# Gated cross-attention, ternary feed-forward, self-attention and expert layers

A Trainium2 kernel in raw Bass, and a series of changes to it. Each change is traced through the code, then its result is given.

The kernel runs its phases as Python coroutines that `run` turns into one static instruction stream per engine, choosing the earliest modelled start and then the lowest priority number. Each step that `run` issues increments its engine's semaphore, or a DMA's own one by 16, and `need` issues a wait for each token that a step names and its engine has not yet waited for. Buffers are fixed ranges of one SBUF tensor `mem` and eight PSUM banks, many of them handed out through `Pool` slots whose `free` tokens guard reuse. Phase B quantises three weight matrices to ternary bf16 chunks and runs a gated feed-forward over 16 token tiles. Phases C to E do attention and experts with fp16 high and low halves, and reuse the memory of earlier phases.

## The inputs

The reference program's inputs, by name, type and shape:

~~~text
x: float32 [8, 256, 512]
ctx_2048: float32 [8, 256, 512]
g_xattn: float32 [2]
g_ffn: float32 [2]
L0_xattn_q_w: float32 [512, 512]
L0_xattn_q_b: float32 [512]
L0_xattn_k_w: float32 [512, 512]
L0_xattn_k_b: float32 [512]
L0_xattn_v_w: float32 [512, 512]
L0_xattn_v_b: float32 [512]
L0_xattn_k_img_w: float32 [512, 512]
L0_xattn_k_img_b: float32 [512]
L0_xattn_v_img_w: float32 [512, 512]
L0_xattn_v_img_b: float32 [512]
L0_xattn_o_w: float32 [512, 512]
L0_xattn_o_b: float32 [512]
L0_xattn_norm_q_w: float32 [512]
L0_xattn_norm_k_w: float32 [512]
L0_xattn_norm_k_img_w: float32 [512]
L0_ffn_w_gate: float32 [2048, 512]
L0_ffn_w_up: float32 [2048, 512]
L0_ffn_w_down: float32 [512, 2048]
L0_ffn_ln_weight: float32 [2048]
L1_xattn_Wq: float32 [512, 2048]
L1_xattn_Wk: float32 [512, 2048]
L1_xattn_Wv: float32 [512, 2048]
L1_xattn_Wo: float32 [2048, 512]
L1_ffn_ln1_w: float32 [512]
L1_ffn_ln2_w: float32 [512]
L1_ffn_kv_d_w: float32 [512, 128]
L1_ffn_q_d_w: float32 [512, 128]
L1_ffn_k_u_w: float32 [128, 256]
L1_ffn_v_u_w: float32 [128, 512]
L1_ffn_q_u_w: float32 [128, 256]
L1_ffn_rope_k_w: float32 [512, 256]
L1_ffn_rope_q_w: float32 [128, 256]
L1_ffn_o_w: float32 [512, 512]
L1_ffn_sh_gate: float32 [512, 256]
L1_ffn_sh_up: float32 [512, 256]
L1_ffn_sh_down: float32 [256, 512]
L1_ffn_r_gate: float32 [7, 512, 256]
L1_ffn_r_up: float32 [7, 512, 256]
L1_ffn_r_down: float32 [7, 256, 512]
L1_ffn_router_w: float32 [512, 7]
L1_ffn_router_b: float32 [7]
~~~

## The kernel

This version passes the check below. Parts that the changes do not touch are left out, as marked.

~~~python
from contextlib import ExitStack
import numpy as np
import concourse.bass as bass
from concourse import mybir
F32 = mybir.dt.float32
F16 = mybir.dt.float16
BF16 = mybir.dt.bfloat16
ALU = mybir.AluOpType
ACT = mybir.ActivationFunctionType
AX_X = mybir.AxisListType.X
P = 128
D = 512
T = 2048
NT = T // P
NP = 4
KB = 1024
MEM = 207 * KB
SA = 16.0
SW = 64.0
SAW = SA * SW
LN_EPS = 1e-5
RMS_EPS = 1e-6
MAGIC = 12582912.0
LN1024 = 6.931471805599453
NEG = -1e30
VERBOSE = False
class Line:
    def __init__(self, sem, step=1):
        self.sem, self.step, self.n, self.when = sem, step, 0, {}
    def mark(self, ins):
        self.n += self.step
        ins.then_inc(self.sem, self.step)
        return (self, self.n)
class Memory:
    def __init__(self, tensor, top=0):
        self.tensor, self.top = tensor, top
    def take(self, shape, dt, parts=P):
        size = {F32: 4, F16: 2, BF16: 2}[dt]
        n = 1
        for s in shape:
            n *= s
        off = self.top
        self.top += (n * size + 31) // 32 * 32
        assert self.top <= MEM, (self.top / KB, shape)
        ap = self.tensor[0:parts, off // 4:off // 4 + (n * size + 3) // 4]
        if dt != F32:
            ap = ap.bitcast(dt)
        if len(shape) == 1:
            return ap
        names = "abcdef"[:len(shape)]
        return ap.rearrange("p (%s) -> p %s" % (" ".join(names), " ".join(names)),
                            **{c: s for c, s in zip(names[1:], shape[1:])})
    def at(self, top):
        return Memory(self.tensor, top)
class Slot:
    def __init__(self, pool, i, ap):
        self.pool, self.i, self.ap, self.free = pool, i, ap, []
        self.name = f"{pool.name}{i}"
    def release(self, *tokens):
        self.free = list(tokens)
        self.pool.idle.append(self)
class Pool:
    def __init__(self, aps, name="", after=()):
        self.name = name
        self.size = len(aps)
        self.idle = [Slot(self, i, ap) for i, ap in enumerate(aps)]
        for s in self.idle:
            s.free = list(after)
class Core:
    def __init__(self, nc, ctx):
        self.nc, self.ctx = nc, ctx
        self.pe, self.dve, self.act, self.pool, self.sp = nc.tensor, nc.vector, nc.scalar, nc.gpsimd, nc.sync
        self.eng = {"pe": self.pe, "dve": self.dve, "act": self.act, "pool": self.pool, "sp": self.sp}
        self.mem = Memory(ctx.enter_context(nc.sbuf_tensor("mem", [P, MEM // 4], F32)))
        self.bank = [ctx.enter_context(nc.psum_tensor(f"bank{i}", [P, 512], F32))[:, :] for i in range(8)]
# ... lines 76 to 83 left out
    def line(self, name, step=1):
        if name not in self.lines:
            self.lines[name] = Line(self.ctx.enter_context(self.nc.semaphore(name)), step)
            self.lines[name].name = name
        return self.lines[name]
    def need(self, eng, tokens):
        for line, n in flat(tokens):
            if self.seen.get((eng, line), 0) < n:
                self.eng[eng].wait_ge(line.sem, n)
                self.seen[eng, line] = n
    def do(self, after, *choices):
        return ("do", after, choices)
    def dma(self, name, out, in_, after=()):
        wire = 128 * size(out) * (2 if out.dtype != F32 else 4) / 360.0
        return ("dma", after, (("sp", 650.0 if out.shape[0] < P else 475.0,
                                (name, 1100.0, wire, lambda: self.sp.dma_start(out, in_))),))
    def flip(self, name, out, in_, after=()):
        n = size(in_)
        return ("dma", after, (("sp", max(1175.0, 350 + 0.875 * n),
                                (name, 1275.0, 0.875 * n, lambda: self.sp.dma_start_transpose(out, in_))),))
    def spawn(self, gen, prio):
        self.count += 1
        self.threads.append([prio, self.count, gen, None])
        self.advance(self.threads[-1], None)
    def when(self, tokens):
        return max((line.when[n] for line, n in flat(tokens)), default=0.0)
    def advance(self, th, value):
        while True:
            try:
                r = th[3] = th[2].send(value)
            except StopIteration:
                th[3] = "done"
                return
            if isinstance(r, Pool):
                if not r.idle:
                    return
                value = r.idle.pop(0)
            elif r[0] in ("do", "dma"):
                return
            elif r in self.tok:
                value = self.tok[r]
            else:
                return
    def wake(self):
        again = True
        while again:
            again = False
            for th in sorted(self.threads, key=lambda x: (x[0], x[1])):
# ... lines 132 to 134 left out
                if isinstance(r, Pool):
                    if r.idle:
                        self.advance(th, r.idle.pop(0))
                        again = True
                elif r[0] not in ("do", "dma") and r in self.tok:
# ... lines 140 to 142 left out
    def run(self):
        while self.threads:
            self.wake()
            best = None
            for th in self.threads:
                r = th[3]
                if isinstance(r, Pool) or r[0] not in ("do", "dma"):
                    continue
                ready = self.when(r[1])
                end, start, ch = min(((max(self.now[ch[0]], ready) + ch[1] * (1 + PRICE[ch[0]]),
                                       max(self.now[ch[0]], ready), ch) for ch in r[2]), key=lambda x: x[0])
                key = (start, th[0], th[1])
                if best is None or key < best[0]:
                    best = (key, th, ch)
            if best is None:
                assert not self.threads, "no coroutine can go on: " + str(
                    sorted((th[0], r.name if isinstance(r := th[3], Pool) else r) for th in self.threads)[:40])
                return
            (start, _, _), th, (eng, cost, fn) = best
            self.need(eng, th[3][1])
            if th[3][0] == "dma":
                name, lead, wire, fn = fn
                self.wire = max(self.wire, start + lead) + wire
                line, late = self.line("d_" + name, 16), self.wire + 910.0 - start
            else:
                line, late = self.line(eng), cost + LATE[eng]
            ins = fn()
            t = line.mark(ins)
            if VERBOSE:
                LOG.append((ins, eng, start, cost, late, [(x[0].name, x[1]) for x in flat(th[3][1])], (line.name, t[1])))
            line.when[t[1]] = start + late
            self.now[eng] = start + cost
            self.busy[eng] += cost
            self.advance(th, t)
LOG = []
PRP = 5
NQS = 4
NCT = 4
ABUFS = (2, 2, 3)
PRICE = {"pe": 0.0, "dve": 1.0, "act": 0.5, "pool": 0.0, "sp": 0.0}
LATE = {"pe": 200.0, "dve": 130.0, "act": 145.0, "pool": 90.0}
def flat(tokens):
    for t in tokens:
        if t is None:
            continue
        if isinstance(t, list) or not isinstance(t[0], Line):
            yield from flat(t)
        else:
            yield t
def size(ap):
    n = 1
    for s in ap.shape[1:]:
        n *= s
    return n
def act(c, out, in_, func=ACT.Copy, psum=False, **kw):
    n = size(in_)
    cost = n * 0.833 + (52 if psum else 94) + sum(0.0 if isinstance(v, float) else 93.0 for v in kw.values())
    return ("act", cost, lambda: c.act.activation(out, in_, func, **kw))
def ts(c, out, in_, s1, s2, op0, op1=None, psum=False):
    n = size(in_)
    cost = n / (0.96 if psum else 1.92) + 69 + sum(60.0 for v in (s1, s2) if v is not None and not isinstance(v, float))
    if op1 is None:
        return ("dve", cost, lambda: c.dve.tensor_scalar(out, in_, s1, None, op0))
    return ("dve", cost, lambda: c.dve.tensor_scalar(out, in_, s1, s2, op0, op1))
def tt(c, out, a, b, op):
    return ("dve", size(out) / 0.96 + 69, lambda: c.dve.tensor_tensor(out, a, b, op))
def stt(c, out, in0, scalar, in1, op0, op1):
    return ("dve", size(out) / 0.96 + 69 + (0 if isinstance(scalar, float) else 60),
            lambda: c.dve.scalar_tensor_tensor(out=out, in0=in0, scalar=scalar, in1=in1, op0=op0, op1=op1))
def cp(c, out, in_, psum=False, fast=False):
    n = size(in_)
    return ("dve", n / (0.96 if psum else 3.84 if fast else 1.92) + 69, lambda: c.dve.tensor_copy(out, in_))
def reduce(c, out, in_, op, **kw):
    return ("dve", size(in_) / 0.96 + 69, lambda: c.dve.tensor_reduce(out, in_, AX_X, op, **kw))
def pts(c, out, in_, s1, s2, op0=ALU.mult, op1=ALU.mult):
    return ("pool", size(in_) * (0.832 if out.dtype != F32 else 1.0) + 162,
            lambda: c.pool.tensor_scalar(out, in_, s1, s2, op0, op1))
def ptt(c, out, a, b, op):
    n = size(out)
    cost = n * (1.887 if out.dtype != F32 else 2.1) + 147 if n > 16 else 150 + 200 * n if op == ALU.pow else 156
    return ("pool", cost, lambda: c.pool.tensor_tensor(out, a, b, op))
def mm(c, out, w, x, first=True, last=True):
    return ("pe", max(26.5, size(x) / 2.4), lambda: c.pe.matmul(out, w, x, start=first, stop=last))
def mm3(c, out, wh, wl, xh, xl, first=True, last=True):
    def go():
        c.pe.matmul(out, wh, xh, start=first, stop=False)
        c.pe.matmul(out, wh, xl, start=False, stop=False)
        return c.pe.matmul(out, wl, xh, start=False, stop=last)
    return ("pe", 3 * max(26.5, size(xh) / 2.4), go)
def tr(c, out, in_):
    return ("pe", 109.0, lambda: c.pe.transpose(out, in_, c.idf))
def several(*parts):
    def go():
        for p in parts:
            ins = p[2]()
        return ins
    return (parts[0][0], sum(p[1] for p in parts), go)
def halves(c, hi, lo, src, after):
    a = yield c.do(after, cp(c, hi, src), pts(c, hi, src, 1.0, 1.0), act(c, hi, src))
    return (yield c.do([a], tt(c, lo, src, hi, ALU.subtract), ptt(c, lo, src, hi, ALU.subtract)))
def psum_halves(c, hi, lo, ps, scale, after):
    s = isinstance(scale, float)
    a = yield c.do(after, act(c, hi, ps, ACT.Copy if s else ACT.Identity, psum=True, scale=scale))
    return (yield c.do([a], stt(c, lo, ps, scale, hi, ALU.mult, ALU.subtract)))
def load_halves(c, hi, lo, src, scale, after=()):
    s = yield c.stage
    v = s.ap[:, 0:size(src)]
    if len(src.shape) == 3:
        v = v.rearrange("p (n m) -> p n m", n=src.shape[1])
    t = yield c.dma(s.name, v, src, s.free)
    a = yield c.do([t, *after], pts(c, v, v, scale, 1.0), act(c, hi, v, scale=scale), ts(c, hi, v, scale, 1.0, ALU.mult, ALU.mult))
    if a[0] is c.lines["pool"]:
        a = yield from halves(c, hi, lo, v, [a])
    else:
        a = yield c.do([a], stt(c, lo, v, scale, hi, ALU.mult, ALU.subtract))
    s.release(a)
    return a
def move(src, dst, n):
    for _ in range(n):
        s = yield src
        t = Slot(dst, s.i, s.ap)
        t.name = s.name
        t.release(s.free)
def into(c, name, gen):
    c.tok[name] = yield from gen
def consts(c, dram):
    m = c.mem
    c.X = m.take([NT, D], F32)
    c.idf = m.take([P], F32)
# ... lines 272 to 280 left out
    c.lnr = m.take([NT], F32)
    c.small = Memory(m.tensor, m.top)
    c.small0 = m.top
    m.top += 3 * KB
    c.stage = Pool([m.take([512], F32) for _ in range(6)], "stage")
    t = yield c.do([], ("dve", 70, lambda: c.dve.memset(c.mhalf, -0.5)))
# ... lines 287 to 306 left out
class Attn32:
    def __init__(self, c, name, causal):
        self.c, self.name, self.causal = c, name, causal
        self.scale = 1.0 / (SA * SA * np.sqrt(32.0))
        self.blocks = [(0, 0), (1, 0), (1, 1)] if causal else [(0, 0), (0, 1), (1, 0), (1, 1)]
        self.nb = len(self.blocks)
    def take(self, m, kind):
        w = 128 * self.nb
        return m.take(*{"SK": ([2, 2, 16, 128], F16), "V": ([2, 2, 512], F16), "Pf": ([2 * w], F32),
                        "Ph": ([2, 2 * w], F16), "PT": ([2, 2 * self.nb, 128], F16), "OT": ([2, 2, 512], F16),
                        "nm": ([4], F32), "sums": ([32], F32)}[kind])
    def batch(self, b, vs, v, xf, G, mask=None):
# ... lines 319 to 321 left out
        for pair in range(8):
# ... lines 323 to 331 left out
            pr = 10 * b + 0.01 * pair
            pf = yield self.Pf
            parts = []
            for x in range(2):
# ... lines 336 to 354 left out
    def head(self, s, sk, h, stack, sums, mask, pf, x):
        c = self.c
        w = 128 * len(self.blocks)
        parts = []
        for qt in range(2):
            nk = 1 if self.causal and qt == 0 else 2
            out = s.ap[:, qt * 256:qt * 256 + nk * 128]
            parts.append(mm(c, out.rearrange("p (a b) -> p a b", a=nk), sk[0:96, 0, qt, h, :], sk[0:96, 1, 0:nk, h, :],
                            True, not self.causal))
            if self.causal:
# ... lines 365 to 434 left out
def phase_a(c, dram):
# ... lines 436 to 438 left out
    W = {k: m.take([4, 2, 512], F16) for k in "okvq"}
    r1 += 8 * KB
    CT = Pool([m.take([4, 2, 128], F16) for _ in range(NCT)], "aCT")
    XT = Pool([m.take([2, 4, 128], F16) for _ in range(3)], "aXT")
    QS = Pool([m.take([16, 128], F16) for _ in range(NQS)], "aQS")
# ... lines 444 to 459 left out
    G = Pool(c.bank[5:8], "aG")
# ... lines 461 to 463 left out
    def weights(kind):
        w = W[kind]
        keys = []
        for k in range(4):
            key = ("a", "W", kind, k)
            keys.append(key)
            c.spawn(into(c, key, load_halves(c, w[:, k, 0, :], w[:, k, 1, :], dram["A_" + kind][:, k, :], SW)), -5)
        ready = []
        for key in keys:
            ready.append((yield key))
        return ready
# ... lines 475 to 494 left out
    def pads():
        r = []
        for q in QS.idle:
            v = q.ap[:, :, 96:128]
            r.append((yield c.do([], ("pool", 300, lambda: c.pool.memset(v, 0.0)))))
            q.free = [r[-1]]
        tok["a", "pads"] = True
# ... lines 502 to 544 left out
    def ctx_tile(i):
        s = yield CT
        a = yield from load_halves(c, s.ap[:, :, 0, :], s.ap[:, :, 1, :], dram["ctxT"][i].rearrange("p (k t) -> p k t", k=4), SA, s.free)
        return s, a
    def x_tile(i):
# ... lines 550 to 562 left out
    def v_tile(i, ct, ready, vs):
        g, t = yield from project("v", lambda k, z: ct.ap[:, k, z, :], ready)
        a = yield from psum_halves(c, vs.ap[:, i % 2, 0, :], vs.ap[:, i % 2, 1, :], g.ap, 1.0 / SW, [t, vs.free])
        g.release(a)
        return t, a
# ... lines 568 to 578 left out
    def batch(b):
# ... lines 580 to 599 left out
        for tl in range(2):
            i = 2 * b + tl
            xt, ready = yield ("a", "xT", i)
            xts.append(xt)
            c.spawn(into(c, ("a", "q", i), normed("q", i, lambda k, z, xt=xt: xt.ap[:, z, k, :], ready)), pr)
        stack, v = [], []
        for tl in range(2):
# ... lines 607 to 617 left out
    def slots():
        for b in range(8):
            tok["a", "sk", b] = yield at.SK
# ... lines 621 to 626 left out
    def over_r1():
        r = []
        for i in (14, 15):
            for k in "kvq":
                r.append((yield ("a", k, i)))
        tok["a", "r1"] = r
    def over():
        for b in range(8):
            yield ("a", "x", b)
        tok["a", "over"] = [c.xready[14], c.xready[15], tok["a", "r1"]]
# ... lines 637 to 641 left out
def phase_b(c, dram, at, G, r1, xf):
    m = c.mem
    tok = c.tok
    lnw = c.mem.at(at.top + 16 * KB).take([2048], F32)
    m = c.small
    onesf = m.take([P], F32)
    sm = m.take([NT, 16], F32)
    part = m.take([3, 16], F32)
    mean = m.take([3, 3], F32)
    magic = m.take([1], F32)
    m = c.mem.at(r1)
    XN = [m.take([512], F32)]
    XQ = [m.take([512], BF16) for _ in range(2)]
    XT = [m.take([4, 128], BF16) for _ in range(2)]
    W = {k: m.take([4, 2048], BF16) for k in "gud"}
    Wd16 = W["d"].rearrange("p k (j n) -> p (k j) n", n=512)
    if VERBOSE:
        print("memory b", c.mem.top / KB)
    H = Pool([], "bH")
    def consts_b():
        tok["b", "onesf"] = yield c.do([], ("dve", 70, lambda: c.dve.memset(onesf, 1.0)))
        tok["b", "magic"] = yield c.do([], ("dve", 70, lambda: c.dve.memset(magic, MAGIC)))
        over = yield ("a", "over")
        tok["b", "lnw"] = yield c.dma("lnw", lnw, dram["B_lnw"].broadcast_to([P, 2048]), over)
    def chunk(k, j):
        return dram["B_" + k][:, j // 4, 512 * (j % 4):512 * (j % 4) + 512]
    def absolute(k, j):
        s = yield c.stage
        t = yield c.dma(s.name, s.ap, chunk(k, j), s.free)
        d = part[:, "gud".index(k), j:j + 1]
        a = yield c.do([t], act(c, s.ap, s.ap, ACT.Abs, accum_out=d),
                       reduce(c, d, s.ap, ALU.add, apply_absolute_value=True))
        s.release(a)
        return a
    def means():
        yield ("a", "x", 0)
        onesf_t = yield ("b", "onesf")
        for n, k in enumerate("gud"):
            r = []
            for j in range(0, 16, 2):
                for x in range(2):
                    c.spawn(into(c, ("b", "abs", k, j + x), absolute(k, j + x)), 88)
                for x in range(2):
                    r.append((yield ("b", "abs", k, j + x)))
            a = yield c.do(r, reduce(c, mean[:, n, 0:1], part[:, n], ALU.add))
            g = yield G
            a = yield c.do([a, onesf_t, g.free], mm(c, g.ap[:, 0:1], onesf, mean[:, n, 0:1]))
            a = yield c.do([a], ts(c, mean[:, n, 1:2], g.ap[:, 0:1], 1.0 / (2048 * 512), 1e-5, ALU.mult, ALU.max))
            g.release(a)
            tok["b", "mean", k] = yield c.do([a], ("dve", 70, lambda n=n: c.dve.reciprocal(mean[:, n, 2:3], mean[:, n, 1:2])))
    def ternary(k, j):
        n = "gud".index(k)
        over = yield ("a", "r1")
        tm = yield ("b", "mean", k)
        s = yield c.stage
        v = s.ap
        t = yield c.dma(s.name, v, chunk(k, j), s.free)
        inv = mean[:, n, 2:3]
        mg = yield ("b", "magic")
        a = yield c.do([t, tm, mg], ts(c, v, v, inv, MAGIC, ALU.mult, ALU.add), pts(c, v, v, inv, MAGIC, ALU.mult, ALU.add),
                       act(c, v, v, ACT.Identity, scale=inv, bias=magic))
        a = yield c.do([a], ts(c, v, v, MAGIC - 1.0, MAGIC + 1.0, ALU.max, ALU.min))
        d = W[k][:, j // 4, 512 * (j % 4):512 * (j % 4) + 512]
        a = yield c.do([a, over], ts(c, d, v, MAGIC, None, ALU.subtract), pts(c, d, v, -MAGIC, 1.0, ALU.add, ALU.mult))
        s.release(a)
        return a
    def weights():
        for k in "gud":
            yield ("b", "mean", k)
            yield ("a", "r1")
            for j in range(16):
                c.spawn(into(c, ("b", "W", k, j), ternary(k, j)), 81 if k != "d" else 93 )
                if j % 2:
                    yield ("b", "W", k, j - 1)
            r = []
            for j in range(16):
                r.append((yield ("b", "W", k, j)))
            tok["b", "W", k] = r
    def col(t, i):
        return sm[:, t, i:i + 1]
    AMX, INV, SX, DG, DU, SS, V, R, AMZ, YA, AM, IV, S, RS, DD, DQ = range(16)
    def tiny(c, after, out, in_, s1, s2, op0, op1):
        return c.do(after, ts(c, out, in_, s1, s2, op0, op1))
    def x_quant(t):
        ln = yield ("b", "ln", t // 2)
        over = yield ("a", "r1")
        tg = yield ("b", "mean", "g")
        tu = yield ("b", "mean", "u")
        xn = yield tok["b", "XN"]
        a = yield c.do([ln, xn.free], ts(c, xn.ap, c.X[:, t, :], c.lnmv[:, t, 0:1], c.lnr[:, t:t + 1], ALU.subtract, ALU.mult))
        a = yield c.do([a], reduce(c, col(t, AMX), xn.ap, ALU.max, apply_absolute_value=True))
        a = yield tiny(c, [a], col(t, AM), col(t, AMX), 1e-5, None, ALU.max, None)
        b1 = yield c.do([a], ("dve", 70, lambda: c.dve.reciprocal(col(t, INV), col(t, AM))))
        yield tiny(c, [a, tg], col(t, DG), col(t, AM), mean[:, 0, 1:2], 1.0 / 127, ALU.mult, ALU.mult)
        dq = yield tiny(c, [a, tu], col(t, DU), col(t, AM), mean[:, 1, 1:2], 1.0 / 127, ALU.mult, ALU.mult)
        a = yield tiny(c, [b1], col(t, SX), col(t, INV), 127.0, None, ALU.mult, None)
        a = yield c.do([a], ts(c, xn.ap, xn.ap, col(t, SX), MAGIC, ALU.mult, ALU.add),
                       pts(c, xn.ap, xn.ap, col(t, SX), MAGIC, ALU.mult, ALU.add))
        xq = yield tok["b", "XQ"]
        a = yield c.do([a, xq.free], ts(c, xq.ap, xn.ap, MAGIC, None, ALU.subtract),
                       pts(c, xq.ap, xn.ap, -MAGIC, 1.0, ALU.add, ALU.mult))
        xn.release(a)
        xt = yield tok["b", "XT"]
        a = yield c.flip(xq.name, xt.ap, xq.ap, [a, xt.free])
        xq.release(a)
        return xt, a, dq
    def gate_up(t):
        xt, ready, dq = yield ("b", "xq", t)
        wg = yield ("b", "W", "g")
        wu = yield ("b", "W", "u")
        h = yield H
        r = []
        for n in range(4):
            cs = slice(n * 512, (n + 1) * 512)
            g = yield G
            for k in range(4):
                a = yield c.do([g.free, ready, wg], mm(c, g.ap, xt.ap[:, k, :], W["g"][:, k, cs], k == 0, k == 3))
            sg = yield c.stage
            s = yield c.do([a, dq, sg.free], act(c, sg.ap, g.ap, ACT.Silu, psum=True, scale=col(t, DG)))
            g.release(s)
            g = yield G
            for k in range(4):
                a = yield c.do([g.free, ready, wu], mm(c, g.ap, xt.ap[:, k, :], W["u"][:, k, cs], k == 0, k == 3))
            c.spawn(into(c, ("b", "h", t, n), product(t, h, cs, g, sg, [a, s, dq, h.free])), 100 + 2 * t)
        xt.release(a)
        tok["b", "hslot", t] = h
        return a
    def product(t, h, cs, g, sg, after):
        a = yield c.do(after, stt(c, h.ap[:, cs], g.ap, col(t, DU), sg.ap, ALU.mult, ALU.mult))
        g.release(a)
        sg.release(a)
        return a
    def h_quant(t):
        r = []
        for n in range(4):
            r.append((yield ("b", "h", t, n)))
        h = yield ("b", "hslot", t)
        tl = yield ("b", "lnw")
        mg = yield ("b", "magic")
        HQ = yield ("b", "HQ")
        hq = yield HQ
        ss = yield c.do([r, hq.free], act(c, hq.ap, h.ap, ACT.Square, accum_out=col(t, SS)))
        tv = yield tiny(c, [ss], col(t, V), col(t, SS), 1.0 / 2048, RMS_EPS, ALU.mult, ALU.add)
        rr = yield c.do([tv, c.t_mhalf], ptt(c, col(t, R), col(t, V), c.mhalf[:, 0:1], ALU.pow))
        m4 = []
        for n in range(4):
            v = h.ap[:, n * 512:(n + 1) * 512]
            m4.append((yield c.do([ss, tl], ptt(c, v, v, lnw[:, n * 512:(n + 1) * 512], ALU.mult),
                                  tt(c, v, v, lnw[:, n * 512:(n + 1) * 512], ALU.mult))))
        a = yield c.do(m4, reduce(c, col(t, AMZ), h.ap, ALU.max, apply_absolute_value=True))
        a = yield c.do([a, rr], ts(c, col(t, AM), col(t, AMZ), col(t, R), 1e-5, ALU.mult, ALU.max))
        dd = yield tiny(c, [a], col(t, DD), col(t, AM), mean[:, 2, 1:2], 1.0 / 127, ALU.mult, ALU.mult)
        a = yield c.do([a], ("dve", 70, lambda: c.dve.reciprocal(col(t, IV), col(t, AM))))
        a = yield tiny(c, [a], col(t, S), col(t, IV), 127.0, None, ALU.mult, None)
        a = yield c.do([a], tt(c, col(t, RS), col(t, S), col(t, R), ALU.mult))
        a = yield c.do([a, mg], act(c, h.ap, h.ap, ACT.Identity, scale=col(t, RS), bias=magic),
                       ts(c, h.ap, h.ap, col(t, RS), MAGIC, ALU.mult, ALU.add),
                       pts(c, h.ap, h.ap, col(t, RS), MAGIC, ALU.mult, ALU.add))
        a = yield c.do([a], ts(c, hq.ap, h.ap, MAGIC, None, ALU.subtract), pts(c, hq.ap, h.ap, -MAGIC, 1.0, ALU.add, ALU.mult))
        h.release(a)
        HT = yield ("b", "HT")
        ht = yield HT
        a = yield c.flip(hq.name, ht.ap, hq.ap, [a, ht.free])
        hq.release(a)
        return ht, a, dd
    def down(t):
        ht, ready, dd = yield ("b", "hq", t)
        wd = yield ("b", "W", "d")
        g = yield G
        for k in range(16):
            a = yield c.do([g.free, ready, wd], mm(c, g.ap, ht.ap[:, k, :], Wd16[:, k, :], k == 0, k == 15))
        ht.release(a)
        b = yield c.do([dd, tok["tg"]], ts(c, col(t, DQ), col(t, DD), c.tg[:, 1:2], None, ALU.mult))
        c.xready[t] = yield c.do([a, b], stt(c, c.X[:, t, :], g.ap, col(t, DQ), c.X[:, t, :], ALU.mult, ALU.add))
        g.release(c.xready[t])
        tok["b", "xt", t] = True
    def tile(t):
        pr = 80 + 2 * t
        c.spawn(into(c, ("b", "xq", t), x_quant(t)), pr - 3)
        c.spawn(into(c, ("b", "gu", t), gate_up(t)), pr)
        c.spawn(into(c, ("b", "hq", t), h_quant(t)), pr)
        c.spawn(down(t), pr)
        yield "tg"
# ... lines 825 to 831 left out
            c.spawn(into(c, ("b", "ln", b), layernorm(c, b, 1.0)), 80 + 4 * b - 3)
            for t in (2 * b, 2 * b + 1):
                yield from tile(t)
    def slots():
        yield ("a", "sk", 7)
        for _ in range(2):
            s = yield at.SK
            v = s.ap.rearrange("p a b h t -> p (a b h t)").bitcast(F32)
            for n in range(2):
                if s.i == 0 and n == 0:
                    tok["c", "XT0"] = [s.free]
                    continue
                h = Slot(H, len(H.idle), v[:, 2048 * n:2048 * n + 2048])
                h.release(s.free)
        over = yield ("a", "over")
        yield from move(at.S, G, 3)
        yield from move(at.O, G, 2)
        m = c.mem.at(at.top)
        tok["b", "HQ"] = Pool([m.take([2048], BF16) for _ in range(2)], "bHQ", over)
        tok["b", "HT"] = Pool([m.take([16, 128], BF16) for _ in range(2)], "bHT", over)
    def overs():
        r = []
        for t in range(NT):
            r = yield ("b", "gu", t)
        tok["b", "over_gu"] = r
        _, t, _ = yield ("b", "hq", NT - 1)
        tok["b", "over_h"] = [r, t]
        yield ("b", "xt", NT - 1)
        tok["b", "over"] = [c.xready[i] for i in range(NT)]
    c.spawn(overs(), -20)
    c.spawn(consts_b(), -4)
    c.spawn(means(), 88)
    c.spawn(weights(), 81)
    c.spawn(main(), 80)
    c.spawn(slots(), 90)
def phase_c(c, dram, at, G, r1):
    tok = c.tok
    top = at.top
    mo = c.mem.at(r1 - 8 * KB)
    CT = [mo.take([4, 2, 512], F16)]
    QKV = [dict(q=mo.take([2, 2, 512], F16), k=mo.take([2, 2, 512], F16), v=mo.take([2, 4, 256], F16)) for _ in range(3)]
    W1 = dict(k=mo.take([4, 2, 256], F16), v=mo.take([4, 2, 256], F16), q=mo.take([4, 2, 256], F16),
              o=mo.take([2, 2, 512], F16))
    Pf = [mo.take([512], F32)]
    W0 = dict(k=mo.take([4, 2, 256], F16), v=mo.take([4, 2, 256], F16))
    Pf += [mo.take([512], F32)]
    assert mo.top == top - 32 * KB
    XT = [mo.take([4, 2, 512], F16) for _ in range(4)]
    Ph = [mo.take([2, 512], F16) for _ in range(3)]
    PT = [mo.take([2, 4, 128], F16) for _ in range(3)]
    OT = [mo.take([2, 2, 512], F16) for _ in range(2)]
    W0["o"] = mo.take([2, 2, 512], F16)
    assert mo.top == top + 24 * KB
    CT += [mo.take([4, 2, 512], F16) for _ in range(3)]
    W0["q"] = mo.take([4, 2, 256], F16)
    Pf += [mo.take([512], F32)]
    nm = Pool([c.small.take([8], F32) for _ in range(6)], "cnm")
    if VERBOSE:
        print("small", (c.small.top - c.small0) / KB)
    NG = 8
    units = [(g, p) for g in range(NG) for p in range(NP)]
    scale = float(1.0 / (SA * SA * np.sqrt(128.0)))
    def ctx_tile(i, after):
        v = CT[i // 4][:, :, :, i % 4 * 128:i % 4 * 128 + 128]
        return (yield from load_halves(c, v[:, :, 0, :], v[:, :, 1, :], dram["ctxT"][i].rearrange("p (k t) -> p k t", k=4),
                                       SA, after))
    def x_tile(i, after):
        ln = yield ("c", "ln", i // 2)
        x = yield c.stage
        a = yield c.do([ln, x.free], ts(c, x.ap, c.X[:, i, :], c.lnmv[:, i, 0:1], c.lnr[:, i:i + 1], ALU.subtract, ALU.mult))
        g = yield G
        t = yield c.do([a, g.free], several(*[tr(c, g.ap[:, k * 128:k * 128 + 128], x.ap[:, k * 128:k * 128 + 128])
                                              for k in range(4)]))
        x.release(t)
        v = XT[i // 4][:, :, :, i % 4 * 128:i % 4 * 128 + 128]
        a = yield from psum_halves(c, v[:, :, 0, :], v[:, :, 1, :], g.ap.rearrange("p (k q) -> p k q", k=4), 1.0, [t, *after])
        g.release(a)
        return a
    def weights(g, w):
        for names in ("kv", "qo"):
            for z, k in enumerate(names):
                r = []
                after = w.free if g or k != "o" else (yield ("b", "over"))
                src = dram["C_" + names][g][:, z]
                for n in range(2):
                    if k == "o":
                        hi, lo, s_ = w.ap[k][:, n, 0, :], w.ap[k][:, n, 1, :], src[:, 512 * n:512 * n + 512]
                    else:
                        hi, lo = (w.ap[k][:, 2 * n:2 * n + 2, x, :] for x in range(2))
                        s_ = src[:, 512 * n:512 * n + 512].rearrange("p (n m) -> p n m", n=2)
                    c.spawn(into(c, ("c", "Wh", g, k, n), load_halves(c, hi, lo, s_, SW, after)), 200 + 8 * g - 7 + 0.1 * n)
                for n in range(2):
                    r.append((yield ("c", "Wh", g, k, n)))
                tok["c", "W", g, k] = (w, r)
    def groups():
        for g in range(NG):
            w = yield tok["c", "Wpool"]
            yield from weights(g, w)
    def project(u, z, kind, hh):
        g, p = units[u]
        w, wr = yield ("c", "W", g, kind)
        src = CT[p] if kind == "k" else XT[p]
        ready = []
        for i in range(4 * p, 4 * p + 4):
            ready.append((yield ("c", "ctx" if kind == "k" else "x", i)))
        b = yield G
# ... lines 938 to 941 left out
        dst = z.ap[kind]
        a = yield from psum_halves(c, dst[:, hh, 0, :], dst[:, hh, 1, :], b.ap, 1.0 / SW, [t, z.free])
        b.release(a)
        return a
    def project_v(u, z, half):
# ... lines 947 to 958 left out
        V = z.ap["v"]
        a = yield from psum_halves(c, V[:, 0, 2 * half:2 * half + 2, :].rearrange("p a b -> p (a b)"),
                                   V[:, 1, 2 * half:2 * half + 2, :].rearrange("p a b -> p (a b)"), b.ap, 1.0 / SW,
                                   [t, z.free])
        b.release(a)
        return a, t
    def item(u, hh, b, z, qk, v, ob):
        Q, K, V = z.ap["q"], z.ap["k"], z.ap["v"]
        SB = yield ("c", "SB")
# ... lines 968 to 976 left out
        a = yield c.do([a], ts(c, n.ap[:, 2:4], n.ap[:, 0:2], scale, None, ALU.mult))
        f = yield tok["c", "Pf"]
        a = yield c.do([a, f.free], several(*[
            act(c, f.ap[:, qt * 256:(qt + 1) * 256], s.ap[:, qt * 256:(qt + 1) * 256], ACT.Exp, psum=True,
# ... lines 981 to 989 left out
        f.release(a)
        pt = yield tok["c", "PT"]
        a = yield c.flip(h.name, pt.ap.rearrange("p z b q -> p (z b) q"), h.ap.rearrange("p z n -> p (z n)"), [a, pt.free])
        h.release(a)
# ... lines 994 to 1010 left out
    def oproj(u, ot):
# ... lines 1012 to 1016 left out
        for tl in range(4):
# ... lines 1018 to 1022 left out
            i = 4 * p + tl
            c.spawn(into(c, ("c", "upd", u, tl), update(b, i, t)), 200 + 2 * u)
        ot.release(t)
        for tl in range(4):
# ... lines 1027 to 1029 left out
        return t
    def update(b, i, t):
        a = yield c.do([t, c.xready[i], tok["tg"]], stt(c, c.X[:, i, :], b.ap, c.xscale[:, 2:3], c.X[:, i, :], ALU.mult, ALU.add))
        b.release(a)
        c.xready[i] = a
        return True
    def attention(u, z):
        OB = yield ("c", "OB")
# ... lines 1038 to 1056 left out
    def driver():
        pool = yield ("c", "QKV")
        for u in range(len(units)):
            z = yield pool
            pr = 200 + 2 * u
            for hh in range(2):
# ... lines 1063 to 1069 left out
    def group_frees():
        for g in range(NG):
            w, _ = yield ("c", "W", g, "o")
            t = yield ("c", "oproj", 4 * g + 3)
            w.release(t)
    def inputs():
        over = yield ("a", "over")
        tok["c", "Wpool"] = Pool([W0], "cW", over)
        c.spawn(groups(), 200)
        for i in range(NT):
# ... lines 1080 to 1082 left out
    def x_inputs():
        for b in range(8):
# ... lines 1085 to 1088 left out
            for t in (2 * b, 2 * b + 1):
                yield ("b", "xt", t)
            c.spawn(into(c, ("c", "ln", b), layernorm(c, b, SA)), 190 + 4 * b)
            for t in (2 * b, 2 * b + 1):
                c.spawn(into(c, ("c", "x", t), x_tile(t, after)), 190 + 4 * b)
    def slots():
        gu = yield ("b", "over_gu")
        tok["c", "QKV"] = Pool(QKV, "cQKV", [gu])
        over = yield ("b", "over")
        w = Slot(tok["c", "Wpool"], 1, W1)
        w.release(over)
        tok["c", "Pf"] = Pool(Pf, "cPf", over)
        tok["c", "Ph"] = Pool(Ph, "cPh", over)
        tok["c", "PT"] = Pool(PT, "cPT", over)
        tok["c", "OT"] = Pool(OT, "cOT", over)
        for name in ("SB", "OB"):
            pool = Pool([], "c" + name)
            yield from move(G, pool, 2)
            tok["c", name] = pool
# ... lines 1108 to 1128 left out
def phase_d(c, dram, G, r1, top):
# ... lines 1130 to 1144 left out
    SK = [at.take(mo, "SK")]
# ... lines 1146 to 1149 left out
    QS = [mo.take([16, 128], F16) for _ in range(2)]
    SK.insert(0, at.take(mo, "SK"))
    Ph = [at.take(mo, "Ph") for _ in range(3)]
    PT = [at.take(mo, "PT") for _ in range(3)]
# ... lines 1154 to 1157 left out
    V = [at.take(mo, "V") for _ in range(2)]
    OT = [at.take(mo, "OT") for _ in range(2)]
# ... lines 1160 to 1162 left out
    def pools(after, **kw):
        for k, aps in kw.items():
            tok["d", k] = Pool(aps, "d" + k, after)
# ... lines 1166 to 1197 left out
    def pads():
        for q in tok["d", "QS"].idle:
            v = q.ap[:, :, 96:128]
            q.free = [(yield c.do([q.free], ("pool", 460, lambda: c.pool.memset(v, 0.0))))]
        tok["d", "pads"] = True
# ... lines 1203 to 1220 left out
    def weights(after):
        w = yield ("d", "ln64")
        r = []
        for k in range(4):
            c.spawn(into(c, ("d", "W1", k), load_halves(c, W1[:, k, 0, :], W1[:, k, 1, :], dram["D_x"][:, k, :],
                                                        ln64[:, 0, k:k + 1], [after, w])), 262)
        for k in range(4):
            r.append((yield ("d", "W1", k)))
        return r
# ... lines 1230 to 1269 left out
    def rotated(kind, i, slot):
# ... lines 1271 to 1290 left out
        ro = g.ap[:, 256:512].rearrange("p (h d) -> p h d", d=16)
        def table(z, lo, hi):
            return rope[:, tl, z, lo:hi].unsqueeze(1).broadcast_to([P, 16, hi - lo])
        tr_ = yield ("d", "rope")
# ... lines 1295 to 1355 left out
    def release_ot(b, ot):
        r = []
        for tl in range(2):
            r.append((yield ("d", "post", 2 * b + tl)))
        ot.release(r)
    def posts():
        for b in range(8):
            ot, done = yield ("d", "OT", b)
            for tl in range(2):
                c.spawn(into(c, ("d", "post", 2 * b + tl), post(2 * b + tl, ot, done)), 300 + 10 * b + 5)
            c.spawn(release_ot(b, ot), -20)
# ... lines 1367 to 1398 left out
    def driver():
        for b in range(8):
            for p in range(b // 2 + 1):
                yield ("c", "xp", p)
            c.spawn(batch(b), 300 + 10 * b - PRP)
    def sks():
        yield ("d", "SK")
        for b in range(8):
            tok["d", "sk", b] = yield at.SK
# ... lines 1408 to 1412 left out
def phase_e(c, dram, G, r1, top, at, X2, rw, ln64):
    tok = c.tok
    NE = 8
# ... lines 1416 to 1421 left out
    HT = [mo.take([2, 2, 512], F16) for _ in range(3)]
    SG = [mo.take([512], F32) for _ in range(2)]
# ... lines 1424 to 1451 left out
    def router():
# ... lines 1453 to 1466 left out
        A, B, C, D_, E, F = ra
        m1, x1, m2, x2, den, rd = rs
        def b7(v):
            return v.unsqueeze(2).broadcast_to([P, NT, 7])
        def row(v):
            return v[:, 0:7].unsqueeze(1).broadcast_to([P, NT, 7])
# ... lines 1473 to 1517 left out
    def product(e, p, ic, bs, ht):
        (g, tg), (u, tu) = bs
        yield ("d", "exps")
        sg = yield tok["e", "SG"]
        s = yield c.do([tg, sg.free], act(c, sg.ap, g.ap, ACT.Silu, psum=True, scale=1.0 / SAW))
        g.release(s)
        h = yield tok["e", "Hf"]
        a = yield c.do([s, tu, h.free], stt(c, h.ap, u.ap, 2.0 / SAW, sg.ap, ALU.mult, ALU.mult))
        u.release(a)
        sg.release(a)
        a = yield from halves(c, ht.ap[:, ic, 0, :], ht.ap[:, ic, 1, :], h.ap, [a, ht.free])
        h.release(a)
        return a
    def down(e, p):
        ht, hr, _ = yield ("e", "up", e, p)
        w, _, q = yield ("e", "W", e)
        tw = None if e == 7 else (yield ("e", "w"))
        for tl in range(4):
            i = 4 * p + tl
            g = yield G
            for k in range(2):
                t = yield c.do([g.free, hr, q], mm3(c, g.ap, ht.ap[:, k, 0, tl * 128:(tl + 1) * 128],
                                                    ht.ap[:, k, 1, tl * 128:(tl + 1) * 128], w.ap[1][:, k, 0, :],
                                                    w.ap[1][:, k, 1, :], k == 0, k == 1))
            sc = c.xscale[:, 3:4] if e == 7 else ra[0][:, i, e:e + 1]
            c.spawn(into(c, ("e", "upd", e, i), update(g, i, t, tw, sc, e)), 400 + 2 * (4 * order.index(e) + p))
        ht.release(t)
        return t
    def update(g, i, t, tw, sc, e):
        a = yield c.do([t, tw, c.xready[i], tok["tg"]], stt(c, c.X[:, i, :], g.ap, sc, c.X[:, i, :], ALU.mult, ALU.add))
        g.release(a)
        c.xready[i] = a
        if e == order[-1]:
            tok["e", "x", i] = True
        return True
    def groups():
        pool = yield ("e", "W")
        for e in order:
            w = yield pool
            yield from load(e, w)
# ... lines 1558 to 1595 left out
def flamingo_gated_pair_of_layers(nc, dram, out, upto="d"):
    with ExitStack() as ctx:
# ... lines 1598 to 1611 left out
        if VERBOSE:
            print("estimated", max(c.now.values()) / 1000, {k: round(v / 1000) for k, v in c.busy.items()}, "semaphores", len(c.lines))
        def store(i):
            return (yield c.dma(f"out{i}", out[i * P:(i + 1) * P, :], c.X[:, i, :], [c.xready[i]]))
        def stores():
            ts_ = []
            for i in range(NT):
                ts_.append((yield from store(i)))
            c.need("sp", ts_)
        c.spawn(stores(), 0)
        c.run()
def chunks(w):
    n = w.shape[0] // P
    return np.ascontiguousarray(w.reshape(n, P, w.shape[1]).transpose(1, 0, 2))
# ... lines 1626 to 1665 left out
_OUT = (8, 256, 512)
def kernel(**inputs):
# ... lines 1668 to 1671 left out
    dram = {k: nc.dram_tensor("in_" + k, v.shape, mybir.dt.from_np(v.dtype), kind="ExternalInput").ap()
            for k, v in arrays.items()}
    out = nc.dram_tensor("out_0", (T, D), F32, kind="ExternalOutput").ap()
# ... lines 1675 to 1678 left out
~~~

## The check

Each version is built for the chip and then run in the instruction-level simulator with its race detector on. The run must end, and the outputs must be finite and agree with the reference within bounds. A version can fail by a data race (a PSUM bank conflict among them), a semaphore race, a deadlock, NaN or inf, wrong values, a read of memory that it has not written, or a refusal by the build. The simulator fills memory that was never written with NaN and refuses most reads of bytes that still belong to an earlier tile.

## Change 1, to the kernel above

~~~diff
--- before.py
+++ after.py
@@ -175,6 +175,8 @@
             self.busy[eng] += cost
             self.advance(th, t)
 LOG = []
+NTERN = 5
+WDP = 93
 PRP = 5
 NQS = 4
 NCT = 4
@@ -747,21 +749,23 @@
         return xt, a, dq
     def gate_up(t):
         xt, ready, dq = yield ("b", "xq", t)
-        wg = yield ("b", "W", "g")
-        wu = yield ("b", "W", "u")
         h = yield H
-        r = []
         for n in range(4):
             cs = slice(n * 512, (n + 1) * 512)
+            w = []
+            for k in range(4):
+                w.append((yield ("b", "W", "g", 4 * k + n)))
             g = yield G
             for k in range(4):
-                a = yield c.do([g.free, ready, wg], mm(c, g.ap, xt.ap[:, k, :], W["g"][:, k, cs], k == 0, k == 3))
+                a = yield c.do([g.free, ready, w], mm(c, g.ap, xt.ap[:, k, :], W["g"][:, k, cs], k == 0, k == 3))
             sg = yield c.stage
             s = yield c.do([a, dq, sg.free], act(c, sg.ap, g.ap, ACT.Silu, psum=True, scale=col(t, DG)))
             g.release(s)
+            for k in range(4):
+                w.append((yield ("b", "W", "u", 4 * k + n)))
             g = yield G
             for k in range(4):
-                a = yield c.do([g.free, ready, wu], mm(c, g.ap, xt.ap[:, k, :], W["u"][:, k, cs], k == 0, k == 3))
+                a = yield c.do([g.free, ready, w], mm(c, g.ap, xt.ap[:, k, :], W["u"][:, k, cs], k == 0, k == 3))
             c.spawn(into(c, ("b", "h", t, n), product(t, h, cs, g, sg, [a, s, dq, h.free])), 100 + 2 * t)
         xt.release(a)
         tok["b", "hslot", t] = h
@@ -790,7 +794,8 @@
                                   tt(c, v, v, lnw[:, n * 512:(n + 1) * 512], ALU.mult))))
         a = yield c.do(m4, reduce(c, col(t, AMZ), h.ap, ALU.max, apply_absolute_value=True))
         a = yield c.do([a, rr], ts(c, col(t, AM), col(t, AMZ), col(t, R), 1e-5, ALU.mult, ALU.max))
-        dd = yield tiny(c, [a], col(t, DD), col(t, AM), mean[:, 2, 1:2], 1.0 / 127, ALU.mult, ALU.mult)
+        td = yield ("b", "mean", "d")
+        dd = yield tiny(c, [a, td], col(t, DD), col(t, AM), mean[:, 2, 1:2], 1.0 / 127, ALU.mult, ALU.mult)
         a = yield c.do([a], ("dve", 70, lambda: c.dve.reciprocal(col(t, IV), col(t, AM))))
         a = yield tiny(c, [a], col(t, S), col(t, IV), 127.0, None, ALU.mult, None)
         a = yield c.do([a], tt(c, col(t, RS), col(t, S), col(t, R), ALU.mult))
@@ -806,7 +811,9 @@
         return ht, a, dd
     def down(t):
         ht, ready, dd = yield ("b", "hq", t)
-        wd = yield ("b", "W", "d")
+        wd = []
+        for j in range(16):
+            wd.append((yield ("b", "W", "d", j)))
         g = yield G
         for k in range(16):
             a = yield c.do([g.free, ready, wd], mm(c, g.ap, ht.ap[:, k, :], Wd16[:, k, :], k == 0, k == 15))
~~~

The change makes `gate_up` and `down` wait for ternary weights chunk by chunk instead of by whole matrix, and makes `h_quant` wait for the `("b", "mean", "d")` token before computing `dd`. Two things are to be checked: whether the key `4 * k + n` names the chunk that each matmul reads, and whether `ternary` can always obtain a `c.stage` slot while `gate_up` holds `sg`.

`ternary(k, j)` writes `W[k][:, j // 4, 512 * (j % 4):512 * (j % 4) + 512]`, and the gate matmul reads `W["g"][:, k, cs]` with `cs` starting at column `n * 512`. For `4 * k + n` with n from 0 to 3, the quotient by 4 is k and the remainder is n, so the key names the chunk read; the `u` keys do the same. `into` stores under each key the token of the chunk's last write. `down` collects all sixteen, which covers `Wd16[:, 0]` to `Wd16[:, 15]`.

`c.stage` has six slots. `gate_up` takes `h` first, and `slots` cuts two `at.SK` slots into four halves, so `H` has at most four slots and at most four `sg` wait for `u` chunks. `g.release(s)` stands before that wait, so no bank is held, and `product` yields a single instruction. At least two slots remain, and `absolute` and `load_halves` wait on no key or pool once they have one. `ternary` waits for `("a", "r1")` and its mean before taking `s`; afterwards it waits only for `("b", "magic")`, a memset without dependencies. It always finishes and releases its slot.

Verdict: it passes the check.

Result: the version passed the check.

## Change 2, to the kernel above

~~~diff
--- before.py
+++ after.py
@@ -790,7 +790,8 @@
                                   tt(c, v, v, lnw[:, n * 512:(n + 1) * 512], ALU.mult))))
         a = yield c.do(m4, reduce(c, col(t, AMZ), h.ap, ALU.max, apply_absolute_value=True))
         a = yield c.do([a, rr], ts(c, col(t, AM), col(t, AMZ), col(t, R), 1e-5, ALU.mult, ALU.max))
-        dd = yield tiny(c, [a], col(t, DD), col(t, AM), mean[:, 2, 1:2], 1.0 / 127, ALU.mult, ALU.mult)
+        td = yield ("b", "mean", "d")
+        dd = yield tiny(c, [a, td], col(t, DD), col(t, AM), mean[:, 2, 1:2], 1.0 / 127, ALU.mult, ALU.mult)
         a = yield c.do([a], ("dve", 70, lambda: c.dve.reciprocal(col(t, IV), col(t, AM))))
         a = yield tiny(c, [a], col(t, S), col(t, IV), 127.0, None, ALU.mult, None)
         a = yield c.do([a], tt(c, col(t, RS), col(t, S), col(t, R), ALU.mult))
~~~

The change makes `h_quant` wait for the `("b", "mean", "d")` token and adds it to the dependencies of the instruction that computes `dd`. Two things are to be checked: whether `means` can always reach that token while `h_quant` holds `h` and `hq`, and whether the token, taken from the reciprocal, also covers the write of `mean[:, 2, 1:2]`.

For `d`, `means` needs sixteen turns of `absolute`, each with one `c.stage` slot, and one bank of `G`. `h_quant` holds slots of `H` and `HQ`, which neither uses. A `gate_up` that waits for `H` holds no stage slot and no bank. One past `H` holds a bank while it waits for `sg`, or `sg` while it waits for a bank. `slots` puts at most four halves into `H`, so at most four of the six stage slots are tied up this way, and `product` yields a single instruction before it releases. `down` asks for `G` only after `("b", "hq", t)`. So stage slots and banks keep coming free, and `means` reaches its third key.

`ts(c, mean[:, n, 1:2], ...)` writes the column that `dd` reads. The reciprocal names that instruction's token in `[a]`, so it starts after the write has completed, and `tok["b", "mean", k]` is the reciprocal's own count on the `dve` line. Waiting for `td` therefore covers both columns, and `dd` reads a written value.

Verdict: it passes the check.

Result: the version passed the check.

## Change 3, to the kernel above

~~~diff
--- before.py
+++ after.py
@@ -911,7 +911,6 @@
         for names in ("kv", "qo"):
             for z, k in enumerate(names):
                 r = []
-                after = w.free if g or k != "o" else (yield ("b", "over"))
                 src = dram["C_" + names][g][:, z]
                 for n in range(2):
                     if k == "o":
@@ -919,7 +918,7 @@
                     else:
                         hi, lo = (w.ap[k][:, 2 * n:2 * n + 2, x, :] for x in range(2))
                         s_ = src[:, 512 * n:512 * n + 512].rearrange("p (n m) -> p n m", n=2)
-                    c.spawn(into(c, ("c", "Wh", g, k, n), load_halves(c, hi, lo, s_, SW, after)), 200 + 8 * g - 7 + 0.1 * n)
+                    c.spawn(into(c, ("c", "Wh", g, k, n), load_halves(c, hi, lo, s_, SW, w.free)), 200 + 8 * g - 7 + 0.1 * n)
                 for n in range(2):
                     r.append((yield ("c", "Wh", g, k, n)))
                 tok["c", "W", g, k] = (w, r)
~~~

The change drops the wait for `("b", "over")` before the first group's `o` weights are loaded, so every load in phase C's `weights` waits on `w.free` alone. Two things are to be checked: whether the last reads of `lnw` precede any write to bytes that `W0["o"]` shares with it, and whether `w.free` covers the previous users of each slot's buffers in every group.

`lnw` has 2048 fp32 values at `at.top + 16 * KB`, so it ends at 24 KB above `top`. `W0["o"]` is 4 KB and `assert mo.top == top + 24 * KB` follows it: it occupies 20 to 24 KB, which are columns 1024 to 2047 of `lnw`. `h_quant` multiplies by those columns for n = 2 and 3 in each of 16 tiles.

Group 0 takes `W0`, whose `free` is the `("a", "over")` tokens, so its `o` load now waits only for phase A, group 0's other loads and a stage slot. `HT` has two slots and `down` keeps one until all d chunks exist, so once a third tile gets `ht` no `ternary` holds a stage slot. `H` allows at most four `gate_up` to compete for the six, and `run` puts start time before priority. So the load is issued while tiles are still ahead.

For later groups, `group_frees` releases after `oproj` of unit `4 * g + 3`, and `W1` waits for `("b", "over")`; those hold. The later tiles multiply by fp16 weight pairs read as fp32, which corrupts `c.X`.

Verdict: it gives wrong values.

Result: the version gave wrong values.

~~~text
output 0 (8, 256, 512): relative error 4.879e+01 (under 2e-2 is asked for); farthest at (4, 235, 51): 636.6729125976562 for -0.15389752388000488
~~~
